# A change to a kernel

A Trainium2 kernel in raw Bass. Each change is traced through the code before it is run; then its result is given, and at the end why.

## The inputs

From the reference program:

~~~python
kernel_name = 'mk_audio_tower_d2_tok_audfeat1024_r4_a8d014'
~~~

The reference program's inputs, by name, type and shape:

~~~text
x: float32 [64, 32, 125]
L0_tok_W: float32 [256, 512]
L0_attn_W_qkv: float32 [256, 4096]
L0_attn_W_out: float32 [2048, 256]
L0_ffn_router_w: float32 [256, 8]
L0_ffn_w1: float32 [8, 256, 704]
L0_ffn_v1: float32 [8, 256, 704]
L0_ffn_w2: float32 [8, 704, 256]
L0_ffn_bias: float32 [256]
L1_attn_w_attn: float32 [256, 768]
L1_attn_b_attn: float32 [768]
L1_attn_la_attn: float32 [256, 16]
L1_attn_lb_attn: float32 [16, 768]
L1_attn_w_proj: float32 [256, 256]
L1_attn_b_proj: float32 [256]
L1_attn_la_proj: float32 [256, 16]
L1_attn_lb_proj: float32 [16, 256]
L1_attn_kv_scale: float32 []
L1_attn_kv_zero_point: float32 []
L1_ffn_W1: float32 [1024, 256]
L1_ffn_b1: float32 [1024]
L1_ffn_W2: float32 [256, 1024]
L1_ffn_b2: float32 [256]
~~~

## The kernel

This version passes the check below. Parts that the changes do not touch are left out, as marked.

~~~python
from contextlib import ExitStack
import concourse.bass as bass
from concourse import mybir
F32 = mybir.dt.float32
BF16 = mybir.dt.bfloat16
I32 = mybir.dt.int32
U32 = mybir.dt.uint32
ALU = mybir.AluOpType
ACT = mybir.ActivationFunctionType
AX = mybir.AxisListType
RMAX = bass.bass_isa.ReduceOp.max
P = 128
B, S, D = 64, 15, 256
T = B * S
NC = 2
TC = T // NC
GRP = 4 * S
NG = T // GRP
GC = NG // NC
GP = 64
NT = T // 120
DK = D // P
KT_TOK = 512 // P
NPAIR = 8
HD0 = 64
NE, F = 8, 704
WE_COLS = DK * 2 * F + 6 * D
W2_AT = DK * 2 * F
EPS = 1e-5
MAGIC = 1.5 * 2.0 ** 23
TOPK = 2
NH1, HD1 = 16, 16
NU = NT // 2
LORA, LORA_SCALE = 16, 2.0
H1 = 1024
HM = H1 // P
NSLOT = (TOPK * T) // P + NE - 1
FH = F // 2
TT = 120
LOGITS_LESS, CHOSEN = 2, 12
def build(nc, a, out, stop=9):
    ctx = ExitStack()
    with ctx:
        def sb(name, shape, dt=F32):
            return ctx.enter_context(nc.sbuf_tensor(name, shape, dt))
        def sem(name):
            return ctx.enter_context(nc.semaphore(name))
        ps = ctx.enter_context(nc.psum_tensor("ps", [P, 8, 512], F32))
# ... lines 49 to 56 left out
        arena = sb("arena", [P, 12352])
        def cut(n0, n):
            return arena[:, n0:n0 + n]
        QT_AT, KT_AT, PT_AT, V_AT, OT_AT, S_AT = 0, 1920, 2880, 3840, 5888, 7808
        MASK_AT, WQKV_AT, WOUT_AT = 9856, 10816, 11840
# ... lines 62 to 65 left out
        ln_sq = cut(V_AT + 1920, 1920).rearrange("p (c k t) -> p c k t", c=NC, k=DK)
        ln_sd = cut(PT_AT, 960).rearrange("p (c t) -> p c t", c=NC)
        qT = cut(QT_AT, 1920).rearrange("p (g h q) -> p g h q", g=NG, h=2)
        kT = cut(KT_AT, 960)
        pT = cut(PT_AT, 960).rearrange("p (g q) -> p g q", g=GC)
        vB = cut(V_AT, 2048).rearrange("p (g d) -> p g d", g=NG)
        oT = cut(OT_AT, 1920).rearrange("p (h t) -> p h t", h=2)
        sc = cut(S_AT, 2048).rearrange("p (c g r k) -> p c g r k", c=NC, g=GC, r=2)
        mask0 = cut(MASK_AT, 960).rearrange("p (n r k) -> p n r k", n=NPAIR, r=2)
        w_qkv = cut(WQKV_AT, 1024).rearrange("p (k n) -> p k n", k=DK)
        w_out = cut(WOUT_AT, 512).rearrange("p (h n) -> p h n", h=2)
        stat0 = sb("stat0", [P, NC, 3, GC * 2])
        xs = nc.dram_tensor("xs", (NSLOT * P, D), F32, kind="Internal").ap()
        ys = nc.dram_tensor("ys", (NSLOT * P, D), F32, kind="Internal").ap()
# ... lines 80 to 88 left out
        def small(n0, n, rows=TT):
            return arena[0:rows, 6528 + n0:6528 + n0 + n]
# ... lines 91 to 110 left out
        before = route_const[:, 0:TT]
# ... lines 112 to 124 left out
        def lay(n0, n):
            return wide[:, n0:n0 + n]
# ... lines 127 to 150 left out
        wqkv_in, wout_in, expert_in = sem("wqkv_in"), sem("wout_in"), sem("expert_in")
        out_done = sem("out_done")
        ones_set, hn_zeroed, blocks_zeroed = sem("ones_set"), sem("hn_zeroed"), sem("blocks_zeroed")
        tok_done, h_tok = sem("tok_done"), sem("h_tok")
        ln_mean, ln_xc_set, ln_sq_set = sem("ln_mean"), sem("ln_xc_set"), sem("ln_sq_set")
        ln_var, ln_sd_set, ln_rs_set, hn_set = sem("ln_var"), sem("ln_sd_set"), sem("ln_rs_set"), sem("hn_set")
        qk_done, qk_copied, v_done = sem("qk_done"), sem("qk_copied"), sem("v_done")
        v_copied = [sem("v_copied0"), sem("v_copied1")]
        s_done, s_masked, s_max, s_less = sem("s_done"), sem("s_masked"), sem("s_max"), sem("s_less")
        exp_done, sum_done, rec_done, prob_set = sem("exp_done"), sem("sum_done"), sem("rec_done"), sem("prob_set")
        t_done, pt_copied, pv_done, ot_copied = sem("t_done"), sem("pt_copied"), sem("pv_done"), sem("ot_copied")
        wo_done, h_att0 = sem("wo_done"), sem("h_att0")
        xs_zero_set, xs_zeroed, route_in = sem("xs_zero_set"), sem("xs_zeroed"), sem("route_in")
        logits_done, rows_turned, rows_copied = sem("logits_done"), sem("rows_turned"), sem("rows_copied")
        route_step, route_exp, count_done = sem("route_step"), sem("route_exp"), sem("count_done")
# ... lines 166 to 189 left out
        def bank(b, n=TC):
            return ps[:, b, 0:n]
        def ln_pe(pe, l, c, wait_h):
            wait_h(pe, c)
            if l == 0 and c == 0:
                pe.wait_ge(ones_set, 3)
            for k in range(DK):
                mm = pe.matmul(bank(4 + c), mean_w[:, :], h[:, k, c * TC:(c + 1) * TC],
                               start=(k == 0), stop=(k == DK - 1))
            mm.then_inc(ln_mean, 1)
        def ln_pe_var(pe, l, c):
            pe.wait_ge(ln_sq_set, 2 * l + c + 1)
            for k in range(DK):
                mm = pe.matmul(bank(6 + c), mean_w[:, :], ln_sq[:, c, k, :], start=(k == 0), stop=(k == DK - 1))
            mm.then_inc(ln_var, 1)
        def ln_dve_center(dve, l, c, wait_h):
            wait_h(dve, c)
            dve.wait_ge(ln_mean, 2 * l + c + 1)
            dve.tensor_tensor(ln_xc[:, c, :, :], h[:, :, c * TC:(c + 1) * TC],
                              bank(4 + c).unsqueeze(1).broadcast_to([P, DK, TC]), ALU.subtract).then_inc(ln_xc_set, 1)
# ... lines 210 to 222 left out
        def ln_act_square(act, l, c):
            act.wait_ge(ln_xc_set, 2 * l + c + 1)
            act.activation(ln_sq[:, c, :, :], ln_xc[:, c, :, :], ACT.Square).then_inc(ln_sq_set, 1)
        def ln_act_sqrt(act, l, c):
            act.wait_ge(ln_var, 2 * l + c + 1)
            if l == 0 and c == 0:
                act.wait_ge(ones_set, 3)
            act.activation(ln_sd[:, c, :], bank(6 + c), ACT.Sqrt, bias=eps[:, 0:1]).then_inc(ln_sd_set, 1)
        def h_after_tok(eng, c):
            eng.wait_ge(h_tok, DK * (c + 1))
        def h_after_att0(eng, c):
            eng.wait_ge(h_att0, 2 * (2 * (NPAIR - 1) + c) + 2)
        def h_after_moe(eng, c):
            eng.wait_ge(h_moe, DK * (c + 1))
        def h_after_att1(eng, c):
            eng.wait_ge(h_att1, DK * (c + 1))
        block = ctx.enter_context(nc.Block())
        @block.sync
        def _(sp):
# ... lines 242 to 244 left out
            sp.dma_start(pe_sb[:, :, :], a["pos_enc"]).then_inc(pe_in, 16)
            sp.dma_start(w_qkv, a["w_qkv"][0]).then_inc(wqkv_in, 16)
            sp.dma_start(ident[:, :], a["identity"]).then_inc(ident_in, 16)
            sp.dma_start(mask0[0:120], a["mask0"]).then_inc(mask0_in, 16)
            sp.dma_start(w_out, a["w_out"][0]).then_inc(wout_in, 16)
            sp.dma_start(router[:, :, :], a["router"]).then_inc(route_in, 16)
            sp.dma_start(route_const[:, :], a["route_const"]).then_inc(route_in, 16)
            sp.dma_start(moe_bias[:, :], a["moe_bias"]).then_inc(route_in, 16)
            sp.wait_ge(xs_zero_set, 1)
            sp.dma_start(xs.rearrange("(n p) d -> p n d", p=P),
                         experts[:, NE - 1, 0:D].unsqueeze(1).broadcast_to([P, NSLOT, D])).then_inc(xs_zeroed, 16)
            sp.dma_start(experts[:, 0, :], a["experts"][0]).then_inc(expert_in, 16)
            def next_out_weights(i):
                sp.wait_ge(wo_done, 4 * i)
                sp.dma_start(w_out, a["w_out"][i]).then_inc(wout_in, 16)
            def next_weights(i):
                sp.wait_ge(qk_done, 6 * i)
                sp.dma_start(w_qkv, a["w_qkv"][i]).then_inc(wqkv_in, 16)
# ... lines 263 to 279 left out
            def load_rows(t, b):
                sp.dma_start(x_in_sb[:, b, :], xs[bass.ts(t, P), :]).then_inc(x_loaded[b], 16)
            def store_rows(t, b):
                sp.wait_ge(y_copied, t + 1)
                sp.dma_start(ys[bass.ts(t, P), :], y_sb[:, b, :]).then_inc(y_stored[b], 16)
# ... lines 285 to 302 left out
        def _(pe):
            pe.wait_ge(wtok_in, 16)
            for c in range(NC):
                pe.wait_ge(x_in[c], 16)
                for m in range(DK):
                    for k in range(KT_TOK):
                        mm = pe.matmul(bank(2 * c + m), w_tok[:, k, m * P:(m + 1) * P], xp[:, c, k, :],
                                       start=(k == 0), stop=(k == KT_TOK - 1))
                    mm.then_inc(tok_done, 1)
            for c in range(NC):
                ln_pe(pe, 0, c, h_after_tok)
            for c in range(NC):
                ln_pe_var(pe, 0, c)
            def project_qk(i, c, first, banks):
                if c == 0:
                    pe.wait_ge(wqkv_in, 16 * i + 16)
                for n in range(3):
                    if not (first and c == 0 and n < 2):
                        if c == 0 or n == 2:
                            pe.wait_ge(qk_copied, 6 * i + 3 * c + n - 1)
                        else:
                            pe.wait_ge(v_copied[n], i + 1)
                    for k in range(DK):
                        mm = pe.matmul(bank(banks[n]), w_qkv[:, k, n * P:(n + 1) * P],
                                       hn[:, k, c * GC:(c + 1) * GC, 0:GRP], start=(k == 0), stop=(k == DK - 1))
                    mm.then_inc(qk_done, 1)
            def scores(i, c, first):
                pe.wait_ge(qk_copied, 6 * i + 3 * c + 3)
                if not (first and c == 0):
                    pe.wait_ge(s_masked, 2 * i + c)
                for g in range(GC):
                    t0 = c * TC + g * GRP
                    for r in range(2):
                        mm = pe.matmul(ps[0:2 * GRP, 2 + r, g * GRP:(g + 1) * GRP],
                                       qT[HD0 * r:HD0 * (r + 1), c * GC + g, :, :].rearrange("p h q -> p (h q)"),
                                       kT[HD0 * r:HD0 * (r + 1), t0:t0 + GRP], start=True, stop=True)
                mm.then_inc(s_done, 1)
            def values(i):
                for vb in range(2):
                    pe.wait_ge(qk_copied, 6 * i + 2 + vb)
                    for t in range(4):
                        for k in range(DK):
                            mm = pe.matmul(ps[:, 1 - vb, t * P:(t + 1) * P],
                                           hn[:, k, 8 * vb + 2 * t:8 * vb + 2 * t + 2, :],
                                           w_qkv[:, k, 3 * P:4 * P], start=(k == 0), stop=(k == DK - 1))
                    mm.then_inc(v_done, 1)
            def turn_probs(i, c, first):
                n = 2 * i + c
                pe.wait_ge(prob_set, n + 1)
                for b in range(2):
                    if not first:
                        pe.wait_ge(pt_copied, 2 * n - 1 + b)
                    for g in range(4):
                        mm = pe.transpose(ps[:, 4 + b, g * 120:(g + 1) * 120],
                                          sc[0:120, c, 4 * b + g, :, :], ident[0:120, 0:120])
                    mm.then_inc(t_done, 1)
            def weigh_values(i, c, first):
                n = 2 * i + c
                if c == 0:
                    for vb in range(2):
                        pe.wait_ge(v_copied[vb], i + 1)
                for b in range(2):
                    pe.wait_ge(pt_copied, 2 * n + b + 1)
                    if not first:
                        pe.wait_ge(h_att0, 2 * n - 1 + b)
                    for g in range(4):
                        mm = pe.matmul(ps[:, 6 + b, g * 120:(g + 1) * 120], vB[:, c * GC + 4 * b + g, :],
                                       pT[:, 4 * b + g, :], start=True, stop=True)
                    mm.then_inc(pv_done, 1)
            def project_out(i, c):
                n = 2 * i + c
                pe.wait_ge(ot_copied, 2 * n + 2)
                if c == 0:
                    pe.wait_ge(wout_in, 16 * i + 16)
                for m in range(DK):
                    for k in range(2):
                        mm = pe.matmul(bank(6 + m), w_out[:, k, m * P:(m + 1) * P],
                                       oT[:, k, c * TC:(c + 1) * TC], start=(k == 0), stop=(k == 1))
                    mm.then_inc(wo_done, 1)
            def pair(i, first=False):
                if first:
                    pe.wait_ge(hn_set, 1)
                project_qk(i, 0, first, [0, 1, 0])
                scores(i, 0, first)
                if not first:
                    turn_probs(i - 1, 1, False)
                    project_out(i - 1, 0)
                    weigh_values(i - 1, 1, False)
                else:
                    pe.wait_ge(hn_set, 2)
                values(i)
                project_qk(i, 1, first, [1, 0, 1])
                scores(i, 1, first)
                if first:
                    pe.wait_ge(ident_in, 16)
                turn_probs(i, 0, first)
                if not first:
                    project_out(i - 1, 1)
                weigh_values(i, 0, first)
            pair(0, first=True)
            with pe.Fori(1, NPAIR) as i:
                pair(i)
            turn_probs(NPAIR - 1, 1, False)
            project_out(NPAIR - 1, 0)
            weigh_values(NPAIR - 1, 1, False)
            project_out(NPAIR - 1, 1)
            for c in range(NC):
                ln_pe(pe, 1, c, h_after_att0)
            for c in range(NC):
# ... lines 412 to 436 left out
            def turn_rows(u, b):
                pe.wait_ge(x_loaded[b], 16 * u + 16)
                for k in range(DK):
                    mm = pe.transpose(ps[:, 7, k * P:(k + 1) * P], x_in_sb[:, b, k * P:(k + 1) * P], ident[:, :])
                mm.then_inc(x_turned, 1)
            def up(t, b, e, banks):
                for j in banks:
                    for k in range(DK):
                        mm = pe.matmul(bank(j, FH), x_T[:, b, k, :],
                                       experts[:, e, k * 2 * F + j * FH:k * 2 * F + (j + 1) * FH],
                                       start=(k == 0), stop=(k == DK - 1))
                    mm.then_inc(up_done, 1)
            def expert_at(t):
                return pe.value_load(expert_of[0:1, bass.ds(t, 1)], min_val=0, max_val=NE - 1)
            def turn_hidden(t, b, first=False):
                pe.wait_ge(hid_set, 2 * t + 2)
                if not first:
                    pe.wait_ge(hidT_a, t)
                    pe.wait_ge(hidT_b, t)
                for f in range(6):
                    n = min(P, F - f * P)
                    mm = pe.transpose(ps[0:n, 4 + f // 4, (f % 4) * P:(f % 4 + 1) * P],
                                      hid[:, b, f * P:f * P + n], ident[:, :])
                    if f in (3, 5):
                        mm.then_inc(hid_turned, 1)
            def down(t, b, first=False):
                e = expert_at(t)
                pe.wait_ge(hidT_a, t + 1)
                pe.wait_ge(hidT_b, t + 1)
                if not first:
                    pe.wait_ge(y_copied, t)
                for f in range(6):
                    n = min(P, F - f * P)
                    mm = pe.matmul(bank(6, D), hid_T[0:n, b, f, :],
                                   experts[0:n, e, W2_AT + f * D:W2_AT + (f + 1) * D], start=(f == 0), stop=(f == 5))
                mm.then_inc(down_done, 1)
            def expert_tile(u, b, at=2):
                t = 2 * u + b
                pe.wait_ge(x_copied, t + 1)
                e = expert_at(t)
                if at > 0:
                    pe.wait_ge(gelu_done, 2 * t)
                up(t, b, e, (0, 1))
                if at > 0:
                    turn_hidden(t - 1, 1 - b, at == 1)
                up(t, b, e, (2, 3))
                if at > 0:
                    down(t - 1, 1 - b, at == 1)
                if at != 3:
                    turn_rows(u + b, 1 - b)
            pe.wait_ge(experts_set, 1)
            turn_rows(0, 0)
            expert_tile(0, 0, at=0)
# ... lines 490 to 606 left out
        def _(act):
# ... lines 608 to 611 left out
            def copy_qk(i, c, first, banks):
                for n in range(3):
                    act.wait_ge(qk_done, 6 * i + 3 * c + n + 1)
                    if not first and n == 0:
                        act.wait_ge(s_done, 2 * i - 1 + c)
                    if n < 2:
                        act.activation(qT[:, c * GC:(c + 1) * GC, n, :],
                                       bank(banks[n]).rearrange("p (g q) -> p g q", g=GC), ACT.Copy,
                                       scale=HD0 ** -0.5).then_inc(qk_copied, 1)
                    else:
                        act.activation(kT[:, c * TC:(c + 1) * TC], bank(banks[n]), ACT.Copy).then_inc(qk_copied, 1)
            def copy_probs(i, c, first):
                n = 2 * i + c
                for b in range(2):
                    act.wait_ge(t_done, 2 * n + b + 1)
                    if not first and b == 0:
                        act.wait_ge(pv_done, 2 * n)
                    act.activation(pT[:, 4 * b:4 * b + 4, :], bank(4 + b), ACT.Copy).then_inc(pt_copied, 1)
            def exps(i, c):
                act.wait_ge(s_less, 2 * i + c + 1)
                act.activation(sc[0:120, c, :, :, 0:GRP], sc[0:120, c, :, :, 0:GRP], ACT.Exp).then_inc(exp_done, 1)
            def copy_values(i, first):
                act.wait_ge(v_done, 2 * i + 1)
                if first:
                    act.wait_ge(blocks_zeroed, 1)
                else:
                    act.wait_ge(pv_done, 4 * i)
                for half in range(2):
                    for r in range(2):
                        ins = act.activation(
                            vB[64 * r:64 * r + 64, half:8:2, 64 * r:64 * r + 64],
                            ps[64 * half:64 * half + 64, 1, 0:512].rearrange("p (t r d) -> p t r d", t=4, r=2)[:, :, r, :],
                            ACT.Copy)
                ins.then_inc(v_copied[0], 1)
            def copy_out(i, c, first):
                n = 2 * i + c
                for b in range(2):
                    act.wait_ge(pv_done, 2 * n + b + 1)
                    if not first and b == 0:
                        act.wait_ge(wo_done, 2 * n - 2)
                    t0 = c * TC + b * 4 * GRP
                    act.activation(oT[:, :, t0:t0 + 4 * GRP].rearrange("p h (g q) -> p g h q", g=4),
                                   bank(6 + b).rearrange("p (g h q) -> p g h q", g=4, h=2),
                                   ACT.Copy).then_inc(ot_copied, 1)
            def pair(i, first=False):
                copy_qk(i, 0, first, [0, 1, 0])
                if not first:
                    copy_probs(i - 1, 1, False)
                    copy_out_late(i - 1)
                exps(i, 0)
                copy_values(i, first)
                copy_qk(i, 1, first, [1, 0, 1])
                copy_probs(i, 0, first)
                copy_out(i, 0, first)
                exps(i, 1)
            def copy_out_late(i):
                n = 2 * i + 1
                for b in range(2):
                    act.wait_ge(pv_done, 2 * n + b + 1)
                    t0 = TC + b * 4 * GRP
                    act.activation(oT[:, :, t0:t0 + 4 * GRP].rearrange("p h (g q) -> p g h q", g=4),
                                   bank(6 + b).rearrange("p (g h q) -> p g h q", g=4, h=2),
                                   ACT.Copy).then_inc(ot_copied, 1)
            pair(0, first=True)
            with act.Fori(1, NPAIR) as i:
                pair(i)
            copy_probs(NPAIR - 1, 1, False)
            copy_out_late(NPAIR - 1)
            for c in range(NC):
                ln_act_square(act, 1, c)
            for c in range(NC):
# ... lines 683 to 685 left out
            for n in range(NT // 2):
                act.wait_ge(rows_turned, n + 1)
                act.activation(hn_rows[0:TT, 2 * n:2 * n + 2, :], ps[0:TT, n, :], ACT.Copy).then_inc(rows_copied, 1)
            def copy_x(t, b):
                act.wait_ge(x_turned, t + 1)
                act.activation(x_T[:, b, :, :], bank(7, D), ACT.Copy).then_inc(x_copied, 1)
            def expert_tile(t, b, at=2):
                for j in range(2):
                    act.wait_ge(up_done, 4 * t + j + 1)
                    act.activation(hid[:, b, j * FH:(j + 1) * FH], bank(j, FH), ACT.Gelu).then_inc(gelu_done, 1)
                if at > 0:
                    copy_hidden(t - 1, 1 - b)
                if at != 3:
                    copy_x(t + 1, 1 - b)
            def copy_hidden(t, b):
                act.wait_ge(hid_turned, 2 * t + 1)
                act.activation(hid_T[:, b, 0:4, :], ps[:, 4, :], ACT.Copy).then_inc(hidT_a, 1)
# ... lines 703 to 732 left out
            def exps1(u):
                act.wait_ge(s1_less, u + 1)
                part = sc1_rows[:, u % 2, :, 0:GRP]
                act.activation(part, part, ACT.Exp).then_inc(exp1_done, 1)
            def copies1(u):
                for n in range(4):
                    act.wait_ge(t1_done, 4 * u + n + 1)
                    act.activation(pT1[:, u % 2, n // 2, 4 * (n % 2):4 * (n % 2) + 4, :], ps[:, 4 + n % 2, :],
                                   ACT.Copy).then_inc(pt1_copied, 1)
                act.wait_ge(pv1_done, u + 1)
                act.activation(oT1[:, :, u * 4 * GRP:(u + 1) * 4 * GRP], bank(6 + u % 2), ACT.Copy).then_inc(ot1_copied, 1)
# ... lines 744 to 763 left out
            for m in range(HM):
                act.wait_ge(hid_rounded, m + 1)
                act.activation(hid_q[:, m, :], hid1[:, m, :], ACT.Copy, bias=-MAGIC).then_inc(hid_q_set, 1)
            for n in range(4):
                c, m = n // 2, n % 2
# ... lines 769 to 772 left out
        def _(dve):
# ... lines 774 to 777 left out
            for c in range(NC):
                for m in range(DK):
                    dve.wait_ge(tok_done, 2 * c + m + 1)
                    dve.tensor_tensor(h[:, m, c * TC:(c + 1) * TC].rearrange("p (b s) -> p b s", s=S),
                                      bank(2 * c + m).rearrange("p (b s) -> p b s", s=S),
                                      pe_sb[:, m, :].unsqueeze(1).broadcast_to([P, TC // S, S]),
                                      ALU.add).then_inc(h_tok, 1)
            for c in range(NC):
                ln_dve_center(dve, 0, c, h_after_tok)
            for c in range(NC):
                ln_dve_scale(dve, 0, c)
            def rows(c):
                return sc[0:120, c, :, :, 0:GRP].rearrange("p g r k -> p (g r) k")
            def stat(c, n):
                return stat0[0:120, c, n, :].unsqueeze(2).broadcast_to([120, 2 * GC, GRP])
            def mask_and_max(i, c, first):
                n = 2 * i + c
                dve.wait_ge(s_done, n + 1)
                if first:
                    dve.wait_ge(mask0_in, 16)
                    dve.wait_ge(blocks_zeroed, 2)
                else:
                    dve.wait_ge(t_done, 2 * n - 2)
                for r in range(2):
                    ins = dve.tensor_tensor(
                        sc[0:120, c, :, r, 0:GRP], ps[0:120, 2 + r, 0:TC].rearrange("p (g k) -> p g k", g=GC),
                        mask0[0:120, i, r, :].unsqueeze(1).broadcast_to([120, GC, GRP]), ALU.add)
                ins.then_inc(s_masked, 1)
                dve.wait_ge(s_masked, n + 1)
                dve.tensor_reduce(stat0[0:120, c, 0, :], rows(c), AX.X, ALU.max).then_inc(s_max, 1)
                dve.wait_ge(s_max, n + 1)
                dve.tensor_tensor(rows(c), rows(c), stat(c, 0), ALU.subtract).then_inc(s_less, 1)
            def sums(i, c):
                n = 2 * i + c
                dve.wait_ge(exp_done, n + 1)
                dve.tensor_reduce(stat0[0:120, c, 1, :], rows(c), AX.X, ALU.add).then_inc(sum_done, 1)
                dve.wait_ge(sum_done, n + 1)
                dve.reciprocal(stat0[0:120, c, 2, :], stat0[0:120, c, 1, :]).then_inc(rec_done, 1)
            def copy_values(i, first):
                dve.wait_ge(v_done, 2 * i + 2)
                if first:
                    dve.wait_ge(blocks_zeroed, 1)
                else:
                    dve.wait_ge(pv_done, 4 * i)
                for half in range(2):
                    for r in range(2):
                        ins = dve.tensor_copy(
                            vB[64 * r:64 * r + 64, 8 + half:16:2, 64 * r:64 * r + 64],
                            ps[64 * half:64 * half + 64, 0, 0:512].rearrange("p (t r d) -> p t r d", t=4, r=2)[:, :, r, :])
                ins.then_inc(v_copied[1], 1)
            def add_out(i, c):
                n = 2 * i + c
                for m in range(DK):
                    dve.wait_ge(wo_done, 2 * n + m + 1)
                    part = h[:, m, c * TC:(c + 1) * TC]
                    dve.tensor_tensor(part, bank(6 + m), part, ALU.add).then_inc(h_att0, 1)
            def pair(i, first=False):
                mask_and_max(i, 0, first)
                if not first:
                    add_out(i - 1, 0)
                sums(i, 0)
                copy_values(i, first)
                mask_and_max(i, 1, first)
                if not first:
                    add_out(i - 1, 1)
                sums(i, 1)
            pair(0, first=True)
            with dve.Fori(1, NPAIR) as i:
                pair(i)
            add_out(NPAIR - 1, 0)
            add_out(NPAIR - 1, 1)
            for c in range(NC):
                ln_dve_center(dve, 1, c, h_after_att0)
            for c in range(NC):
                ln_dve_scale(dve, 1, c)
            steps = 0
            def step(ins):
                nonlocal steps
                steps += 1
                ins.then_inc(route_step, 1)
                dve.wait_ge(route_step, steps)
            def over(x, axis, shape):
                return x.unsqueeze(axis).broadcast_to(shape)
# ... lines 861 to 898 left out
            def add_moe(c):
                dve.wait_ge(y_turned, 4 * c + 4)
                for m in range(DK):
                    part = h[:, m, c * TC:(c + 1) * TC]
                    dve.scalar_tensor_tensor(part, bank(2 * c + m), moe_bias[:, m:m + 1], part,
                                             ALU.add, ALU.add).then_inc(h_moe, 1)
            def gate_values(t, b):
                for j in range(2):
                    dve.wait_ge(gelu_done, 2 * t + j + 1)
                    dve.wait_ge(up_done, 4 * t + j + 3)
                    part = hid[:, b, j * FH:(j + 1) * FH]
                    dve.tensor_tensor(part, bank(2 + j, FH), part, ALU.mult).then_inc(hid_set, 1)
            def copy_turned(t, b):
                dve.wait_ge(hid_turned, 2 * t + 2)
                dve.tensor_copy(hid_T[:, b, 4, :], ps[:, 5, 0:P])
                dve.tensor_copy(hid_T[0:F - 5 * P, b, 5, :], ps[0:F - 5 * P, 5, P:2 * P]).then_inc(hidT_b, 1)
            def copy_y(u, b, first=False):
                dve.wait_ge(down_done, 2 * u + b + 1)
                if not first:
                    dve.wait_ge(y_stored[b], 16 * u)
                dve.tensor_copy(y_sb[:, b, :], bank(6, D)).then_inc(y_copied, 1)
            def expert_tile(u, b, first=False):
                copy_turned(2 * u + b - 1, 1 - b)
                gate_values(2 * u + b, b)
                copy_y(u + b - 1, 1 - b, first)
# ... lines 924 to 978 left out
            def rows1(u):
                return sc1_rows[:, u % 2, :, 0:GRP]
            def stats1(u, n):
                return stat1[:, u % 2, n, :].unsqueeze(2).broadcast_to([P, 2 * NH1, GRP])
# ... lines 983 to 998 left out
            def sums1(u):
                dve.wait_ge(exp1_done, u + 1)
                dve.tensor_reduce(stat1[:, u % 2, 1, :], rows1(u), AX.X, ALU.add).then_inc(sum1_done, 1)
                dve.wait_ge(sum1_done, u + 1)
                dve.reciprocal(stat1[:, u % 2, 2, :], stat1[:, u % 2, 1, :]).then_inc(rec1_done, 1)
# ... lines 1004 to 1036 left out
                def col(i):
                    return q_stat[:, at + i:at + i + 1]
                def then(ins):
                    nonlocal n
                    n += 1
                    ins.then_inc(step_sem, 1)
                    dve.wait_ge(step_sem, n)
# ... lines 1044 to 1089 left out
        def _(pool):
            pool.memset(experts[:, NE - 1, 0:D], 0.0).then_inc(xs_zero_set, 1)
            pool.memset(ones[:, :], 1.0).then_inc(ones_set, 1)
            pool.wait_ge(hn_set, 2)
            pool.memset(vB, 0.0).then_inc(blocks_zeroed, 1)
            pool.memset(sc[:, :, :, :, GRP:GP], 0.0).then_inc(blocks_zeroed, 1)
            def normalise(i, c):
                n = 2 * i + c
                pool.wait_ge(rec_done, n + 1)
                part = sc[0:120, c, :, :, 0:GRP].rearrange("p g r k -> p (g r) k")
                pool.tensor_tensor(part, part, stat0[0:120, c, 2, :].unsqueeze(2).broadcast_to([120, 2 * GC, GRP]),
                                   ALU.mult).then_inc(prob_set, 1)
            with pool.Fori(0, NPAIR) as i:
                normalise(i, 0)
                normalise(i, 1)
            pool.wait_ge(slots_set, 1)
            pool.wait_ge(xs_zeroed, 16)
            for t in range(NT):
                if t % 2 == 0:
                    pool.wait_ge(rows_copied, t // 2 + 1)
                for n in range(TOPK):
                    pool.indirect_dma_start(
                        out=xs, out_offset=bass.IndirectOffsetOnAxis(ap=slots[:, n * NT + t:n * NT + t + 1], axis=0),
                        in_=hn_rows[0:TT, t, :], in_offset=None).then_inc(scattered, 16)
            for b in range(2):
                pool.wait_ge(y_stored[b], 16 * (NSLOT // 2))
            for t in range(NT):
                for n in range(TOPK):
                    pool.indirect_dma_start(
                        out=y_got[0:TT, n, t, :], out_offset=None, in_=ys,
                        in_offset=bass.IndirectOffsetOnAxis(ap=slots[:, n * NT + t:n * NT + t + 1], axis=0))\
                        .then_inc(got[t], 16)
            pool.wait_ge(down_done, NSLOT)
            pool.memset(q1[:, :, :, GRP:GP], 0.0).then_inc(lay_zeroed, 1)
            pool.memset(v1B, 0.0).then_inc(lay_zeroed, 1)
            pool.memset(sc1_rows[:, :, :, GRP:GP], 0.0).then_inc(lay_zeroed, 1)
            pool.wait_ge(inv_set, 1)
            v_steps = 0
            for c in range(NC):
                pool.wait_ge(v1_biased, 2 * c + 2)
                vc = v1[:, 4 * c:4 * c + 4, :]
                for s1, s2, op0, op1 in ((inv_scale, kv_zero, ALU.mult, ALU.add), (0.0, 255.0, ALU.max, ALU.min),
                                         (MAGIC, MAGIC, ALU.add, ALU.subtract),
                                         (kv_zero, kv_scale, ALU.subtract, ALU.mult)):
                    pool.tensor_scalar(vc, vc, s1, s2, op0, op1).then_inc(v1_step, 1)
                    v_steps += 1
                    pool.wait_ge(v1_step, v_steps)
            def normalise1(u):
                pool.wait_ge(rec1_done, u + 1)
                part = sc1_rows[:, u % 2, :, 0:GRP]
                pool.tensor_tensor(part, part, stat1[:, u % 2, 2, :].unsqueeze(2).broadcast_to([P, 2 * NH1, GRP]),
                                   ALU.mult).then_inc(prob1_set, 1)
            pool.wait_ge(w_max, 2)
            pool.partition_all_reduce(q_stat[:, 2:4], q_stat[:, 0:2], P, RMAX).then_inc(w_all, 1)
            for u in range(NU):
                normalise1(u)
            pool.wait_ge(x_range, 2)
            pool.partition_all_reduce(q_stat[:, 24:26], q_stat[:, 8:10], P, RMAX).then_inc(x_all, 1)
            pool.wait_ge(hid_range, 2)
            pool.partition_all_reduce(q_stat[:, 48:50], q_stat[:, 10:12], P, RMAX).then_inc(hid_all, 1)
def position_table():
    import numpy as np
    pos = np.arange(S, dtype=np.float32)[:, None]
    div = np.exp(np.arange(0, D, 2, dtype=np.float32) * np.float32(-(np.log(10000.0) / D)))
    pe = np.zeros((S, D), dtype=np.float32)
    pe[:, 0::2] = np.sin(pos * div)
    pe[:, 1::2] = np.cos(pos * div)
    return pe
def layer0_mask():
    import numpy as np
    slopes = (np.float64(2.0) ** (-2.0 ** -2.0)) ** np.arange(1, 33, dtype=np.float32)
    slopes = slopes.astype(np.float32)
    b, t = np.divmod(np.arange(GRP), S)
    seen = (b[:, None] == b[None, :]) & (t[:, None] >= t[None, :])
    rel = (t[None, :] - t[:, None]).astype(np.float32)
    m = np.empty((2, GRP, 16, GRP), np.float32)
    for hq in range(2):
        for kv in range(16):
            m[hq, :, kv, :] = np.where(seen, slopes[2 * kv + hq] * rel, np.float32(-1e30))
    return m.reshape(120, 8, 2, GRP)
def layer1_masks():
    import numpy as np
    b, t = np.divmod(np.arange(GRP), S)
    seen = (b[:, None] == b[None, :]) & (t[:, None] >= t[None, :])
    m = np.zeros((2, GP, GRP), np.float32)
    m[:, 0:GRP, :] = np.where(seen, np.float32(0), np.float32(-1e30))
    odd = (np.arange(P) // HD1) % 2
    return np.concatenate([np.stack([1 - odd, odd], axis=1).astype(np.float32), m.reshape(P, GRP)], axis=1)
def kernel(**inputs):
# ... lines 1179 to 1209 left out
    arrays["route_const"] = np.concatenate([(r120[:, None] < r120[None, :]).astype(np.float32),
                                            np.tile(row, (TT, 1))], axis=1)
# ... lines 1212 to 1227 left out
    for name, x in arrays.items():
        x = np.ascontiguousarray(x)
        sent[name + "_dram"] = x
        aps[name] = nc.dram_tensor(name + "_dram", x.shape, mybir.dt.from_np(x.dtype), kind="ExternalInput").ap()
    out = nc.dram_tensor("out_dram", (P, DK, T), F32, kind="ExternalOutput").ap()
# ... lines 1233 to 1237 left out
~~~

## The check

Each version is built for the chip and then run in the instruction-level simulator with its race detector on. The run must end, and the outputs must be finite and agree with the reference within bounds. A version can fail by a data race, a semaphore race, a deadlock, NaN or inf, wrong values, a read of memory that it has not written, or a refusal by the build. The simulator fills memory that was never written with NaN and refuses most reads of bytes that still belong to an earlier tile.

## Change 1, to the kernel above

~~~diff
--- before.py
+++ after.py
@@ -66,7 +66,7 @@
         ln_sq = cut(V_AT + 1920, 1920).rearrange("p (c k t) -> p c k t", c=NC, k=DK)
         ln_sd = cut(PT_AT, 960).rearrange("p (c t) -> p c t", c=NC)
         qT = cut(QT_AT, 1920).rearrange("p (g h q) -> p g h q", g=NG, h=2)
-        kT = cut(KT_AT, 960)
+        kB = cut(KT_AT, 960).rearrange("p (g r k) -> p g r k", g=GC, r=2)
         pT = cut(PT_AT, 960).rearrange("p (g q) -> p g q", g=GC)
         vB = cut(V_AT, 2048).rearrange("p (g d) -> p g d", g=NG)
         oT = cut(OT_AT, 1920).rearrange("p (h t) -> p h t", h=2)
@@ -151,7 +151,8 @@
         wqkv_in, wout_in, expert_in = sem("wqkv_in"), sem("wout_in"), sem("expert_in")
         out_done = sem("out_done")
         ones_set, hn_zeroed, blocks_zeroed = sem("ones_set"), sem("hn_zeroed"), sem("blocks_zeroed")
-        tok_done, h_tok = sem("tok_done"), sem("h_tok")
+        keys_zeroed = sem("keys_zeroed")
+        tok_done, h_added = sem("tok_done"), sem("h_added")
         ln_mean, ln_xc_set, ln_sq_set = sem("ln_mean"), sem("ln_xc_set"), sem("ln_sq_set")
         ln_var, ln_sd_set, ln_rs_set, hn_set = sem("ln_var"), sem("ln_sd_set"), sem("ln_rs_set"), sem("hn_set")
         qk_done, qk_copied, v_done = sem("qk_done"), sem("qk_copied"), sem("v_done")
@@ -159,7 +160,7 @@
         s_done, s_masked, s_max, s_less = sem("s_done"), sem("s_masked"), sem("s_max"), sem("s_less")
         exp_done, sum_done, rec_done, prob_set = sem("exp_done"), sem("sum_done"), sem("rec_done"), sem("prob_set")
         t_done, pt_copied, pv_done, ot_copied = sem("t_done"), sem("pt_copied"), sem("pv_done"), sem("ot_copied")
-        wo_done, h_att0 = sem("wo_done"), sem("h_att0")
+        wo_done = sem("wo_done")
         xs_zero_set, xs_zeroed, route_in = sem("xs_zero_set"), sem("xs_zeroed"), sem("route_in")
         logits_done, rows_turned, rows_copied = sem("logits_done"), sem("rows_turned"), sem("rows_copied")
         route_step, route_exp, count_done = sem("route_step"), sem("route_exp"), sem("count_done")
@@ -228,10 +229,12 @@
             if l == 0 and c == 0:
                 act.wait_ge(ones_set, 3)
             act.activation(ln_sd[:, c, :], bank(6 + c), ACT.Sqrt, bias=eps[:, 0:1]).then_inc(ln_sd_set, 1)
+        def added(n, m):
+            return DK * NC + DK * n + m + 1
         def h_after_tok(eng, c):
-            eng.wait_ge(h_tok, DK * (c + 1))
+            eng.wait_ge(h_added, DK * (c + 1))
         def h_after_att0(eng, c):
-            eng.wait_ge(h_att0, 2 * (2 * (NPAIR - 1) + c) + 2)
+            eng.wait_ge(h_added, added(2 * (NPAIR - 1) + c, DK - 1))
         def h_after_moe(eng, c):
             eng.wait_ge(h_moe, DK * (c + 1))
         def h_after_att1(eng, c):
@@ -322,21 +325,21 @@
                             pe.wait_ge(qk_copied, 6 * i + 3 * c + n - 1)
                         else:
                             pe.wait_ge(v_copied[n], i + 1)
+                    col = (n + 2) % 3 * P
                     for k in range(DK):
-                        mm = pe.matmul(bank(banks[n]), w_qkv[:, k, n * P:(n + 1) * P],
+                        mm = pe.matmul(bank(banks[n]), w_qkv[:, k, col:col + P],
                                        hn[:, k, c * GC:(c + 1) * GC, 0:GRP], start=(k == 0), stop=(k == DK - 1))
                     mm.then_inc(qk_done, 1)
             def scores(i, c, first):
                 pe.wait_ge(qk_copied, 6 * i + 3 * c + 3)
-                if not (first and c == 0):
-                    pe.wait_ge(s_masked, 2 * i + c)
-                for g in range(GC):
-                    t0 = c * TC + g * GRP
-                    for r in range(2):
-                        mm = pe.matmul(ps[0:2 * GRP, 2 + r, g * GRP:(g + 1) * GRP],
-                                       qT[HD0 * r:HD0 * (r + 1), c * GC + g, :, :].rearrange("p h q -> p (h q)"),
-                                       kT[HD0 * r:HD0 * (r + 1), t0:t0 + GRP], start=True, stop=True)
-                mm.then_inc(s_done, 1)
+                for b in range(2):
+                    if not (first and c == 0):
+                        pe.wait_ge(s_masked, 4 * i + 2 * c - 1 + b)
+                    for g in range(4):
+                        mm = pe.matmul(ps[0:2 * GRP, 2 + b, g * 120:(g + 1) * 120],
+                                       qT[:, c * GC + 4 * b + g, :, :].rearrange("p h q -> p (h q)"),
+                                       kB[:, 4 * b + g, :, :].rearrange("p r k -> p (r k)"), start=True, stop=True)
+                    mm.then_inc(s_done, 1)
             def values(i):
                 for vb in range(2):
                     pe.wait_ge(qk_copied, 6 * i + 2 + vb)
@@ -346,66 +349,67 @@
                                            hn[:, k, 8 * vb + 2 * t:8 * vb + 2 * t + 2, :],
                                            w_qkv[:, k, 3 * P:4 * P], start=(k == 0), stop=(k == DK - 1))
                     mm.then_inc(v_done, 1)
-            def turn_probs(i, c, first):
-                n = 2 * i + c
+            def turn_probs(n, c, first=False):
                 pe.wait_ge(prob_set, n + 1)
                 for b in range(2):
                     if not first:
                         pe.wait_ge(pt_copied, 2 * n - 1 + b)
+                        pe.wait_ge(h_added, added(n - 2, b))
                     for g in range(4):
                         mm = pe.transpose(ps[:, 4 + b, g * 120:(g + 1) * 120],
                                           sc[0:120, c, 4 * b + g, :, :], ident[0:120, 0:120])
                     mm.then_inc(t_done, 1)
-            def weigh_values(i, c, first):
-                n = 2 * i + c
-                if c == 0:
-                    for vb in range(2):
-                        pe.wait_ge(v_copied[vb], i + 1)
+            def weigh_values(i, n, c, first=False):
+                pe.wait_ge(v_copied[c], i + 1)
                 for b in range(2):
                     pe.wait_ge(pt_copied, 2 * n + b + 1)
                     if not first:
-                        pe.wait_ge(h_att0, 2 * n - 1 + b)
+                        pe.wait_ge(ot_copied, 2 * n - 1 + b)
                     for g in range(4):
                         mm = pe.matmul(ps[:, 6 + b, g * 120:(g + 1) * 120], vB[:, c * GC + 4 * b + g, :],
                                        pT[:, 4 * b + g, :], start=True, stop=True)
                     mm.then_inc(pv_done, 1)
-            def project_out(i, c):
-                n = 2 * i + c
+            def project_out(i, n, c, last=False):
                 pe.wait_ge(ot_copied, 2 * n + 2)
                 if c == 0:
                     pe.wait_ge(wout_in, 16 * i + 16)
                 for m in range(DK):
+                    if last:
+                        pe.wait_ge(qk_copied, 6 * NPAIR)
+                    else:
+                        pe.wait_ge(pt_copied, 2 * n + 3 + m)
                     for k in range(2):
-                        mm = pe.matmul(bank(6 + m), w_out[:, k, m * P:(m + 1) * P],
+                        mm = pe.matmul(bank(m if last else 4 + m), w_out[:, k, m * P:(m + 1) * P],
                                        oT[:, k, c * TC:(c + 1) * TC], start=(k == 0), stop=(k == 1))
                     mm.then_inc(wo_done, 1)
             def pair(i, first=False):
                 if first:
                     pe.wait_ge(hn_set, 1)
                 project_qk(i, 0, first, [0, 1, 0])
+                if not first:
+                    turn_probs(2 * i - 1, 1)
                 scores(i, 0, first)
                 if not first:
-                    turn_probs(i - 1, 1, False)
-                    project_out(i - 1, 0)
-                    weigh_values(i - 1, 1, False)
+                    project_out(i - 1, 2 * i - 2, 0)
+                    weigh_values(i - 1, 2 * i - 1, 1)
                 else:
                     pe.wait_ge(hn_set, 2)
                 values(i)
                 project_qk(i, 1, first, [1, 0, 1])
-                scores(i, 1, first)
                 if first:
                     pe.wait_ge(ident_in, 16)
-                turn_probs(i, 0, first)
+                turn_probs(2 * i, 0, first)
+                scores(i, 1, first)
                 if not first:
-                    project_out(i - 1, 1)
-                weigh_values(i, 0, first)
+                    project_out(i - 1, 2 * i - 1, 1)
+                weigh_values(i, 2 * i, 0, first)
             pair(0, first=True)
             with pe.Fori(1, NPAIR) as i:
                 pair(i)
-            turn_probs(NPAIR - 1, 1, False)
-            project_out(NPAIR - 1, 0)
-            weigh_values(NPAIR - 1, 1, False)
-            project_out(NPAIR - 1, 1)
+            turn_probs(2 * NPAIR - 1, 1)
+            project_out(NPAIR - 1, 2 * NPAIR - 2, 0)
+            weigh_values(NPAIR - 1, 2 * NPAIR - 1, 1)
+            project_out(NPAIR - 1, 2 * NPAIR - 1, 1, last=True)
             for c in range(NC):
                 ln_pe(pe, 1, c, h_after_att0)
             for c in range(NC):
@@ -472,18 +476,18 @@
                 mm.then_inc(down_done, 1)
             def expert_tile(u, b, at=2):
                 t = 2 * u + b
+                e = expert_at(t)
                 pe.wait_ge(x_copied, t + 1)
-                e = expert_at(t)
                 if at > 0:
                     pe.wait_ge(gelu_done, 2 * t)
                 up(t, b, e, (0, 1))
                 if at > 0:
                     turn_hidden(t - 1, 1 - b, at == 1)
                 up(t, b, e, (2, 3))
+                if at != 3:
+                    turn_rows(u + b, 1 - b)
                 if at > 0:
                     down(t - 1, 1 - b, at == 1)
-                if at != 3:
-                    turn_rows(u + b, 1 - b)
             pe.wait_ge(experts_set, 1)
             turn_rows(0, 0)
             expert_tile(0, 0, at=0)
@@ -612,16 +616,21 @@
             def copy_qk(i, c, first, banks):
                 for n in range(3):
                     act.wait_ge(qk_done, 6 * i + 3 * c + n + 1)
-                    if not first and n == 0:
-                        act.wait_ge(s_done, 2 * i - 1 + c)
-                    if n < 2:
-                        act.activation(qT[:, c * GC:(c + 1) * GC, n, :],
+                    if n == 0:
+                        if first and c == 0:
+                            act.wait_ge(keys_zeroed, 1)
+                        else:
+                            act.wait_ge(s_done, 4 * i + 2 * c)
+                        for r in range(2):
+                            ins = act.activation(kB[HD0 * r:HD0 * (r + 1), :, r, :],
+                                                 ps[HD0 * r:HD0 * (r + 1), banks[n], 0:TC]
+                                                 .rearrange("p (g k) -> p g k", g=GC), ACT.Copy)
+                        ins.then_inc(qk_copied, 1)
+                    else:
+                        act.activation(qT[:, c * GC:(c + 1) * GC, n - 1, :],
                                        bank(banks[n]).rearrange("p (g q) -> p g q", g=GC), ACT.Copy,
                                        scale=HD0 ** -0.5).then_inc(qk_copied, 1)
-                    else:
-                        act.activation(kT[:, c * TC:(c + 1) * TC], bank(banks[n]), ACT.Copy).then_inc(qk_copied, 1)
-            def copy_probs(i, c, first):
-                n = 2 * i + c
+            def copy_probs(n, first=False):
                 for b in range(2):
                     act.wait_ge(t_done, 2 * n + b + 1)
                     if not first and b == 0:
@@ -635,7 +644,7 @@
                 if first:
                     act.wait_ge(blocks_zeroed, 1)
                 else:
-                    act.wait_ge(pv_done, 4 * i)
+                    act.wait_ge(pv_done, 4 * i - 2)
                 for half in range(2):
                     for r in range(2):
                         ins = act.activation(
@@ -643,12 +652,9 @@
                             ps[64 * half:64 * half + 64, 1, 0:512].rearrange("p (t r d) -> p t r d", t=4, r=2)[:, :, r, :],
                             ACT.Copy)
                 ins.then_inc(v_copied[0], 1)
-            def copy_out(i, c, first):
-                n = 2 * i + c
+            def copy_out(n, c):
                 for b in range(2):
                     act.wait_ge(pv_done, 2 * n + b + 1)
-                    if not first and b == 0:
-                        act.wait_ge(wo_done, 2 * n - 2)
                     t0 = c * TC + b * 4 * GRP
                     act.activation(oT[:, :, t0:t0 + 4 * GRP].rearrange("p h (g q) -> p g h q", g=4),
                                    bank(6 + b).rearrange("p (g h q) -> p g h q", g=4, h=2),
@@ -656,27 +662,20 @@
             def pair(i, first=False):
                 copy_qk(i, 0, first, [0, 1, 0])
                 if not first:
-                    copy_probs(i - 1, 1, False)
-                    copy_out_late(i - 1)
+                    copy_probs(2 * i - 1)
                 exps(i, 0)
+                if not first:
+                    copy_out(2 * i - 1, 1)
                 copy_values(i, first)
                 copy_qk(i, 1, first, [1, 0, 1])
-                copy_probs(i, 0, first)
-                copy_out(i, 0, first)
+                copy_probs(2 * i, first)
                 exps(i, 1)
-            def copy_out_late(i):
-                n = 2 * i + 1
-                for b in range(2):
-                    act.wait_ge(pv_done, 2 * n + b + 1)
-                    t0 = TC + b * 4 * GRP
-                    act.activation(oT[:, :, t0:t0 + 4 * GRP].rearrange("p h (g q) -> p g h q", g=4),
-                                   bank(6 + b).rearrange("p (g h q) -> p g h q", g=4, h=2),
-                                   ACT.Copy).then_inc(ot_copied, 1)
+                copy_out(2 * i, 0)
             pair(0, first=True)
             with act.Fori(1, NPAIR) as i:
                 pair(i)
-            copy_probs(NPAIR - 1, 1, False)
-            copy_out_late(NPAIR - 1)
+            copy_probs(2 * NPAIR - 1)
+            copy_out(2 * NPAIR - 1, 1)
             for c in range(NC):
                 ln_act_square(act, 1, c)
             for c in range(NC):
@@ -781,7 +780,7 @@
                     dve.tensor_tensor(h[:, m, c * TC:(c + 1) * TC].rearrange("p (b s) -> p b s", s=S),
                                       bank(2 * c + m).rearrange("p (b s) -> p b s", s=S),
                                       pe_sb[:, m, :].unsqueeze(1).broadcast_to([P, TC // S, S]),
-                                      ALU.add).then_inc(h_tok, 1)
+                                      ALU.add).then_inc(h_added, 1)
             for c in range(NC):
                 ln_dve_center(dve, 0, c, h_after_tok)
             for c in range(NC):
@@ -792,18 +791,18 @@
                 return stat0[0:120, c, n, :].unsqueeze(2).broadcast_to([120, 2 * GC, GRP])
             def mask_and_max(i, c, first):
                 n = 2 * i + c
-                dve.wait_ge(s_done, n + 1)
                 if first:
                     dve.wait_ge(mask0_in, 16)
                     dve.wait_ge(blocks_zeroed, 2)
                 else:
                     dve.wait_ge(t_done, 2 * n - 2)
-                for r in range(2):
-                    ins = dve.tensor_tensor(
-                        sc[0:120, c, :, r, 0:GRP], ps[0:120, 2 + r, 0:TC].rearrange("p (g k) -> p g k", g=GC),
-                        mask0[0:120, i, r, :].unsqueeze(1).broadcast_to([120, GC, GRP]), ALU.add)
-                ins.then_inc(s_masked, 1)
-                dve.wait_ge(s_masked, n + 1)
+                for b in range(2):
+                    dve.wait_ge(s_done, 2 * n + b + 1)
+                    dve.tensor_tensor(
+                        sc[0:120, c, 4 * b:4 * b + 4, :, 0:GRP],
+                        ps[0:120, 2 + b, 0:TC].rearrange("p (g r k) -> p g r k", g=4, r=2),
+                        mask0[0:120, i, :, :].unsqueeze(1).broadcast_to([120, 4, 2, GRP]), ALU.add).then_inc(s_masked, 1)
+                dve.wait_ge(s_masked, 2 * n + 2)
                 dve.tensor_reduce(stat0[0:120, c, 0, :], rows(c), AX.X, ALU.max).then_inc(s_max, 1)
                 dve.wait_ge(s_max, n + 1)
                 dve.tensor_tensor(rows(c), rows(c), stat(c, 0), ALU.subtract).then_inc(s_less, 1)
@@ -825,12 +824,12 @@
                             vB[64 * r:64 * r + 64, 8 + half:16:2, 64 * r:64 * r + 64],
                             ps[64 * half:64 * half + 64, 0, 0:512].rearrange("p (t r d) -> p t r d", t=4, r=2)[:, :, r, :])
                 ins.then_inc(v_copied[1], 1)
-            def add_out(i, c):
+            def add_out(i, c, last=False):
                 n = 2 * i + c
                 for m in range(DK):
                     dve.wait_ge(wo_done, 2 * n + m + 1)
                     part = h[:, m, c * TC:(c + 1) * TC]
-                    dve.tensor_tensor(part, bank(6 + m), part, ALU.add).then_inc(h_att0, 1)
+                    dve.tensor_tensor(part, bank(m if last else 4 + m), part, ALU.add).then_inc(h_added, 1)
             def pair(i, first=False):
                 mask_and_max(i, 0, first)
                 if not first:
@@ -845,7 +844,7 @@
             with dve.Fori(1, NPAIR) as i:
                 pair(i)
             add_out(NPAIR - 1, 0)
-            add_out(NPAIR - 1, 1)
+            add_out(NPAIR - 1, 1, last=True)
             for c in range(NC):
                 ln_dve_center(dve, 1, c, h_after_att0)
             for c in range(NC):
@@ -1090,6 +1089,8 @@
         def _(pool):
             pool.memset(experts[:, NE - 1, 0:D], 0.0).then_inc(xs_zero_set, 1)
             pool.memset(ones[:, :], 1.0).then_inc(ones_set, 1)
+            pool.wait_ge(tok_done, DK * NC)
+            pool.memset(kB, 0.0).then_inc(keys_zeroed, 1)
             pool.wait_ge(hn_set, 2)
             pool.memset(vB, 0.0).then_inc(blocks_zeroed, 1)
             pool.memset(sc[:, :, :, :, GRP:GP], 0.0).then_inc(blocks_zeroed, 1)
~~~

### Trace

1. The diff in order.
 - `kT` becomes `kB`: same arena columns 1920..2880, 8 groups × 2 × 60 = 960.
 - Semaphores: `keys_zeroed` and `h_added` replace `h_tok` and `h_att0`; `added(n, m)` is new.
 - `project_qk`: weight column order. `scores`: banks 2+b, `s_masked` and `s_done` twice per half.
 - `turn_probs`, `weigh_values`, `project_out`: new waits; the projection moves to banks 4,5, the last one to 0,1. PE `pair` order changes.
 - MoE `expert_tile`: `expert_at` and `turn_rows` move earlier.
 - ACT: `copy_qk`, `copy_probs`, `copy_values` (`4 * i - 2`), `copy_out` without its `wo_done` wait, pair order.
 - DVE: `mask_and_max` by bank, `add_out` banks. Pool: memset of `kB`.

2. Who zeroes `kB`? Pool writes all 128 partitions after `tok_done` 4 = DK·NC, the full count of token groups. ACT's first key copy waits `keys_zeroed` 1. Each copy writes only partitions 64r..64r+63 in block r, so the off-diagonal blocks stay zero in every trip. Could LN data lie at 1920..2880 during the memset? The printed cuts are `ln_sd` at 2880..3840 and `ln_sq` at 5760..7680, both outside. The `ln_xc` cut and the token buffers are in left-out lines, so their place is not judged.

3. Scores algebra. `col = (n + 2) % 3 * P` gives 256, 0, 128: keys, query 0, query 1. ACT copies n=0 to `kB` and n=1,2 to `qT` index n-1. The 128-row contraction against diagonal blocks yields columns (r k) for rows (h q); 4×120 = 480 fp32 fit a bank. DVE reads `(g r k)` with g=4, r=2 and adds `mask0[0:120, i, :, :]` broadcast over g. The three free dims fit tensor_tensor's 3-D patterns, since the Trainium skill (SBUF page) takes partitions from dim 0 separately. One input is in PSUM, one in SBUF: legal. Layout agrees with the transposes.

4. Counts for `kB` and banks 2,3. `s_done` before half (i,c) is 2(2i+c) = 4i+2c, the value ACT waits for before overwriting the single `kB`: (0,1) waits 2, (4,0) waits 16, (7,1) waits 30. It covers the `qT` half too. `s_masked` for b is 4i+2c-1+b: half 1 waits 1 and 2, half 15 waits 29 and 30, exactly the previous half's read of that bank. The reduce waits `2 * n + 2`, both masks.

5. Banks 0,1. At (i,0), n=0 waits 6i-1 (previous c=1, n=1, bank 0); n=1 waits 6i; n=2 waits 6i+1. `values` waits 6i+2 for bank 1 and 6i+3 for bank 0. At c=1, n=0,1 wait both `v_copied`, n=2 waits 6i+4. The last projection waits 48, all `qk_copied`. No reader is uncovered.

6. Banks 4,5 now alternate between transposes and projections. turn(n) waits `pt_copied` 2n-1+b (copy of n-1) and `added(n-2, b)`. For n=1 the latter is 3+b, already met by the token adds. For n=2 it is 5+b, add_out(0). For n=15 it is 31+b, add_out(13). Projection n waits `pt_copied` 2n+3+m, the copy of transpose n+1 from bank 4+m: for n=0, 3 and 4; for n=14, 31 and 32. PE has issued turn(n+1) before it in each pair and in the tail. DVE and ACT therefore alternate ordered.

7. Is `oT` overwritten too early without `wo_done`? copy_out(2i) waits `pv_done` of weigh(2i), issued after project_out(2i-1) and (2i-2); copy_out(2i-1) similarly follows project_out(2i-3). The TensorE page states that MATMULs complete in program order, so the increment proves the older reads finished. Banks 6,7: weigh(n) waits `ot_copied` 2n-1+b, the previous copy.

8. `vB` and `pT`. ACT writes groups 0..7 after `pv_done` 4i-2, which is weigh(2i-2) complete, their only reader. DVE writes 8..15 after 4i. weigh waits `v_copied[c]` ≥ i+1 for its own half; for (i-1,1) that is i. `copy_probs(n)` waits 2n, all of weigh(n-1).

9. Does the new order form a cycle? Trip i=0: keys copied, scores(0,0), values, project(0,1), turn(0), scores(0,1), weigh(0). ACT does exps(0,0), value and qk copies, copy_probs(0), exps(0,1), copy_out(0); exps(0,1) needs only scores(0,1), before weigh(0). Trip i=1: turn(1) needs `prob_set` 2, from exps(0,1), sums and Pool, all available. scores(1,0) then feeds mask(1,0). project_out(0) needs `ot_copied` 2 and `pt_copied` 3,4; ACT reaches copy_probs(1) before exps(1,0). weigh(1) feeds copy_out(1), then value copies free project(1,1). DVE's add_out(0) precedes sums(1,0), and turn(2) needs both: no cycle. project_out(1) needs `ot_copied` 4 and `pt_copied` 5,6, available before weigh(2). Trip 7 repeats this at `prob_set` 14 and 15. In the tail turn(15), project 14, weigh 15, project 15 match ACT and DVE order.

10. `h_added` is raised by DVE alone: 4 token adds, then 32. `h_after_att0` waits 34 and 36. LN 1 (`ln_pe(pe, 1, c, h_after_att0)`) writes banks 4,5 after 34, which covers DVE's read of projection 14; banks 6,7 follow `ot_copied` 32. `ln_sq` overlaps `oT` and `vB`, but DVE centers only after its wait on `wo_done` 32, and ACT squares after that.

11. Weights. `w_qkv` reload waits `qk_done` 6i; values(i-1) precedes the last of those in PE order. `w_out` reload waits `wo_done` 4i, two projections per trip, so no read of the old matrix remains.

12. MoE. `expert_at` reads `expert_of` after `experts_set`. `turn_rows` writes bank 7 after `x_copied` t+1, so ACT's read is over; down uses bank 6. ACT's x_T write for t+1 follows GELU of t, hence up(t-1) is complete. Could SP hold the load for t+1 behind the store for t-1, which waits down(t-1)? The SP loop is in left-out lines; the printed `load_rows` carries no such wait, so no cycle is shown.

13. Weighing. No fault follows from the printed lines. The riskiest new access is the projection into banks 4,5, closed by `pe.wait_ge(pt_copied, 2 * n + 3 + m)` and `pe.wait_ge(h_added, added(n - 2, b))`. What remains open is the unseen layout at 1920..2880 and the SP order. The forecast is that the version passes.

Verdict before the run: it passes the check (chance of passing: 86 in 100).

### Result

The version passed the check.

## Why change 1 passed

A near version failed with a data race:

~~~text
PsumBankConflict: PSUM bank conflict (core 0): DVE READ(ps) and the earlier PE WRITE(ps) both use PSUM bank 4, partitions 0-31, and nothing orders them: the earlier instruction is PE instruction #698 and engine DVE is only synchronized with PE instructions through #694.
Prior Instruction I-549 :  PE Matmult out=[dt.float32@ps_set+2048:[[4096, 128], [1, 480]]] in=[dt.float32@h_set+960:[[1920, 128], [1, 480]], dt.float32@mean_w_set:[[128, 128], [1, 128]]] start_tensor_calc=False stop_tensor_calc=True tile_size=(128, 128) tile_position=(0, 0)  update:S[ln_mean]++1
[cut]
~~~

From that version to this one:

~~~diff
--- before.py
+++ after.py
@@ -376,9 +376,9 @@
                 for m in range(DK):
                     if last:
-                        pe.wait_ge(h_added, added(n - 1, m))
+                        pe.wait_ge(qk_copied, 6 * NPAIR)
                     else:
                         pe.wait_ge(pt_copied, 2 * n + 3 + m)
                     for k in range(2):
-                        mm = pe.matmul(bank(4 + m), w_out[:, k, m * P:(m + 1) * P],
+                        mm = pe.matmul(bank(m if last else 4 + m), w_out[:, k, m * P:(m + 1) * P],
                                        oT[:, k, c * TC:(c + 1) * TC], start=(k == 0), stop=(k == 1))
                     mm.then_inc(wo_done, 1)
@@ -825,10 +825,10 @@
                             ps[64 * half:64 * half + 64, 0, 0:512].rearrange("p (t r d) -> p t r d", t=4, r=2)[:, :, r, :])
                 ins.then_inc(v_copied[1], 1)
-            def add_out(i, c):
+            def add_out(i, c, last=False):
                 n = 2 * i + c
                 for m in range(DK):
                     dve.wait_ge(wo_done, 2 * n + m + 1)
                     part = h[:, m, c * TC:(c + 1) * TC]
-                    dve.tensor_tensor(part, bank(4 + m), part, ALU.add).then_inc(h_added, 1)
+                    dve.tensor_tensor(part, bank(m if last else 4 + m), part, ALU.add).then_inc(h_added, 1)
             def pair(i, first=False):
                 mask_and_max(i, 0, first)
@@ -845,5 +845,5 @@
                 pair(i)
             add_out(NPAIR - 1, 0)
-            add_out(NPAIR - 1, 1)
+            add_out(NPAIR - 1, 1, last=True)
             for c in range(NC):
                 ln_dve_center(dve, 1, c, h_after_att0)
~~~

The weakest place is the end of layer 0's attention, where `project_out` for n = 15 meets the mean matmuls of `ln_pe(pe, 1, c, h_after_att0)`. `ln_pe(pe, 1, 0)` waits only for `h_added` at `added(14, 1)` = 4 + 28 + 2 = 34, then writes bank 4. That count covers DVE's reads of projection 14, but `add_out(7, 1)` raises 35 and 36 after it.

The near version put projection 15 in `bank(4 + m)`. DVE's read of it at bank 4 was then unordered with the mean matmul. The message names that matmul: offset 2048 = 4 × 512 is bank 4, `h_set+960` is k = 1 of c = 0, with `ln_mean`. Counting back from #698 over `ln_pe` and projection 15, #694 is the second matmul of m = 0, which is what DVE's `wo_done` 31 proves. The unnamed read is therefore likely `add_out` m = 0.

Here `bank(m if last else 4 + m)` on both engines moves it to banks 0 and 1. `pe.wait_ge(qk_copied, 6 * NPAIR)` (48) orders it after ACT's last reads there, and the `v_copied` waits had covered the value reads. Bank 5 waits for 36. The deciding rule, one bank and shared partitions used by two engines without order, comes from the message and from the Trainium skill's PSUM page.

The trace in hindsight. The forecast was right. Step 10 decided it, with 34 and 36 recounted correctly, together with step 5's `qk_copied` 48 for the last projection. Step 10 did not spell out that 34 leaves projection 15's reads (35, 36) open and that only the move to banks 0 and 1 makes this harmless; step 13 ranked the ordinary projections as riskiest instead. Steps 2 and 12 rested partly on left-out lines: the arena use at columns 1920..2880 and the SP store and load order. The pass settles both doubts for the simulated run only; a chip run is not run.

To carry over. When a change moves a matmul output to other PSUM banks inside a loop, check its last trip against the next phase's first write to those banks, and compare that write's wait count with the increment raised by the last reader.
